# A change to a kernel

A Trainium2 kernel in Tile for eight cores. Each change is traced through the code before it is run; then its result is given, and at the end why.

## The inputs

From the reference program:

~~~python
kernel_name = 'mk_sandwich_d1_jaxref_r8_f4ca7e'
~~~

The reference program's inputs, by name, type and shape, before any split over the cores:

~~~text
L0_attn_x: bfloat16 [8, 512, 128]
L0_attn_w_q: bfloat16 [16, 64, 128]
L0_attn_w_k: bfloat16 [16, 64, 128]
L0_attn_w_v: bfloat16 [16, 64, 128]
L0_attn_w_o: bfloat16 [1024, 128]
L0_ffn_wqkv: bfloat16 [2, 128, 1536]
L0_ffn_q_scale: bfloat16 [2, 64]
L0_ffn_k_scale: bfloat16 [2, 64]
L0_ffn_wo: bfloat16 [2, 512, 128]
L0_ffn_ln_g: bfloat16 [2, 128]
L0_ffn_ln_b: bfloat16 [2, 128]
L0_ffn_w1: bfloat16 [2, 128, 682]
L0_ffn_b1: bfloat16 [2, 682]
L0_ffn_w2: bfloat16 [2, 341, 128]
L0_ffn_b2: bfloat16 [2, 128]
~~~

## The kernel

This version passes the check below.

~~~python
import math
import numpy as np
import ml_dtypes
import concourse.bass as bass
from concourse import mybir
BF = mybir.dt.bfloat16
F32 = mybir.dt.float32
AF = mybir.ActivationFunctionType
OP = mybir.AluOpType
AX = mybir.AxisListType
T = 512
HID = 341
SET_E = "natural_log_exp_and_others"
SET_G = "gelu_and_others"
def input_shard_spec():
    return {"L0_attn_x": (("core_a", "core_b", "hbm"), None, None)}
def _const_mats():
    eye = np.eye(128, dtype=np.float64)
    cen = eye - 1.0 / 128
    cl = cen.copy()
    cl[64:] = 0
    cu = cen.copy()
    cu[:64] = 0
    ones = np.full((128, 128), 1.0 / 128)
    brow = np.zeros((128, 128))
    brow[0] = 1
    brow[32] = 1
    blk = np.zeros((128, 2))
    blk[:64, 0] = 1
    blk[64:, 1] = 1
    key = np.arange(128)[:, None]
    q = np.arange(64)[None, :]
    ok = (key - q >= 0) & (key - q <= 64)
    m = np.where(ok, 0.0, -1e30)
    m_first = np.where(ok & (key >= 64), 0.0, -1e30)
    std = np.concatenate([m, m] * 4, axis=1)
    first = np.concatenate([m_first, m] * 4, axis=1)
    el = eye.copy()
    el[64:] = 0
    eu = eye.copy()
    eu[:64] = 0
    a = np.concatenate([eye, cen, ones, blk], axis=1)
    b = np.concatenate([cl, cu, brow, std, first, el, eu], axis=1)
    return a.astype(ml_dtypes.bfloat16), b.astype(ml_dtypes.bfloat16)
def _rope_tables():
    dh = 64
    half = np.arange(0, dh, 2, dtype=np.float32)
    inv = (1.0 / 10000.0 ** (half / dh)).astype(np.float32)
    t = np.arange(T, dtype=np.float32)
    fr = t[:, None] * inv[None, :]
    fr = np.concatenate([fr, fr], axis=-1).astype(np.float64)
    base = ((half + 0.4 * dh) / (1.4 * dh)).astype(np.float64)
    power = (t.astype(np.float64) - T // 2) / 32.0
    sc = base[None, :] ** power[:, None]
    sc = np.concatenate([sc, sc], axis=-1)
    sgn = np.where(np.arange(dh) < 32, -1.0, 1.0)
    a = np.stack([np.cos(fr) * sc, np.cos(fr) / sc], axis=1)
    b = np.stack([np.sin(fr) * sc * sgn, np.sin(fr) / sc * sgn], axis=1)
    a = a.reshape(4, 128, 2, 64).transpose(1, 0, 2, 3).reshape(128, 512)
    b = b.reshape(4, 128, 2, 64).transpose(1, 0, 2, 3).reshape(128, 512)
    return np.concatenate([a, b], axis=1).astype(np.float32)
def kernel(tc, ins, outs):
    nc = tc.nc
    PS = bass.MemoryType.PSUM
    x = ins["L0_attn_x"]
    out = outs[0]
    ca, cb = _const_mats()
    ca_d = nc.inline_tensor(ca, name="const_a")
    cb_d = nc.inline_tensor(cb, name="const_b")
    rope_d = nc.inline_tensor(_rope_tables(), name="const_rope")
    nosync = mybir.DependencyInfo(mybir.DependencyClass.NoSync, mybir.DependencyReason.DATA)
    with (
        tc.tile_pool(name="cst", bufs=1) as cst,
        tc.tile_pool(name="wk", bufs=4) as wk,
        tc.tile_pool(name="pp", bufs=6) as pp,
        tc.tile_pool(name="psM", bufs=8, space=PS) as psM,
    ):
        phase = {"load": None, "insts": []}
        def new_phase(table):
            ld = nc.scalar.preload_act_table_set(table)
            for i in phase["insts"]:
                tc.add_manual_dep(ld.ins, i.ins.name, nosync, reason="table order")
            phase["load"], phase["insts"] = ld, [ld]
        def act(o, i, f, **kw):
            r = nc.scalar.activation(o, i, f, **kw)
            if phase["load"] is not None:
                tc.add_manual_dep(r.ins, phase["load"].ins.name, nosync, reason="table order")
            phase["insts"].append(r)
            return r
        def M(name="psm"):
            return psM.tile([128, 512], F32, name=name, tag="M")
        xT = cst.tile([128, T], BF, name="xT")
        wT = [cst.tile([128, 1024], BF, name=f"w{i}T") for i in range(3)]
        cat = cst.tile([128, ca_d.shape[1]], BF, name="cat")
        cbt = cst.tile([128, cb_d.shape[1]], BF, name="cbt")
        rope = cst.tile([128, 2, 4, 2, 64], F32, name="rope")
        nc.scalar.dma_start(out=cat[:], in_=ca_d[:, :])
        nc.sync.dma_start_transpose(out=xT[:].unsqueeze(1), in_=x[0])
        for wt, nm in zip(wT, ("L0_attn_w_q", "L0_attn_w_k", "L0_attn_w_v")):
            nc.sync.dma_start_transpose(out=wt[:].unsqueeze(1), in_=ins[nm][:, :, :].flatten_outer_dims())
        new_phase(SET_E)
        eye = cat[:, 0:128]
        cen = cat[:, 128:256]
        ones = cat[:, 256:384]
        blk = cat[:, 384:386]
        cen_l = cbt[:, 0:128]
        cen_u = cbt[:, 128:256]
        brow = cbt[:, 256:384]
        m_std = cbt[:, 384:896]
        m_first = cbt[:, 896:1408]
        eye_l = cbt[:, 1408:1536]
        eye_u = cbt[:, 1536:1664]
        wqkv = cst.tile([128, 2, 1536], BF, name="wqkv")
        qk_s = cst.tile([128, 2, 2, 64], BF, name="qk_s")
        wo1 = cst.tile([128, 8, 128], BF, name="wo1")
        wo = cst.tile([128, 2, 4, 128], BF, name="wo")
        w1 = cst.tile([128, 2, 2 * HID], BF, name="w1")
        w2 = cst.tile([128, 2, 3, 128], BF, name="w2")
        b1r = cst.tile([1, 2, 2 * HID], BF, name="b1r")
        vecs = cst.tile([128, 3, 2], BF, name="vecs")
        w1g = cst.tile([128, 2, 6, 128], BF, name="w1g")
        b1z = cst.tile([128, 2, 6, 128], BF, name="b1z")
        V1 = cst.tile([128, 4, 16, 65], BF, name="V1")
        VO = cst.tile([128, 2, 4, 8, 65], BF, name="VO")
        VE = cst.tile([128, 2, 4, 8, 65], BF, name="VE")
        QK = cst.tile([128, 2, 8, 64 + T], BF, name="QK")
        OTL = cst.tile([128, 2, 4, T], BF, name="OTL")
        UT = cst.tile([128, 2, 3, T], BF, name="UT")
        XS = [cst.tile([128, T + 1], BF, name=f"XS{i}") for i in range(4)]
        eps = cst.tile([128, 1], F32, name="eps")
        lnb = cst.tile([128, 1], F32, name="lnb")
        nc.vector.memset(eps[:], 1e-5)
        mhalf = cst.tile([128, 2], F32, name="mhalf")
        nc.vector.memset(mhalf[:], -0.5)
        nc.vector.memset(lnb[:], 0.5 * 17 * math.log(2.0))
        nc.gpsimd.memset(V1[:, :, :, 64:65], 1.0)
        nc.gpsimd.memset(w2[64:128, :, 2], 0.0)
        for t_ in XS:
            nc.gpsimd.memset(t_[:], 0.0)
        nc.vector.memset(b1z[:], 0.0)
        nc.vector.memset(w1g[:, :, 2:6:3, 85:128], 0.0)
        sp = nc.sync.dma_start
        sp(out=wo1[:], in_=ins["L0_attn_w_o"][:, :].rearrange("(k p) d -> p k d", p=128))
        sp(out=wqkv[:, 0], in_=ins["L0_ffn_wqkv"][0])
        sp(out=cbt[:], in_=cb_d[:, :])
        sp(out=rope[:].rearrange("p a b c d -> p (a b c d)"), in_=rope_d[:, :])
        for i, nm in enumerate(("L0_ffn_q_scale", "L0_ffn_k_scale")):
            sp(out=qk_s[:, :, i, :], in_=ins[nm][:, :].partition_broadcast(128))
        with nc.allow_non_contiguous_dma(reason="small vectors"):
            sp(out=wo[:], in_=ins["L0_ffn_wo"][:, :, :].rearrange("l (k p) d -> p l k d", p=128))
            for i, nm in enumerate(("L0_ffn_ln_g", "L0_ffn_ln_b", "L0_ffn_b2")):
                sp(out=vecs[:, i, :], in_=ins[nm][:, :].rearrange("l p -> p l"), allow_slow_non_contiguous=True)
            sp(out=w1[:], in_=ins["L0_ffn_w1"][:, :, :].rearrange("l c n -> c l n"))
            sp(out=b1r[:], in_=ins["L0_ffn_b1"][:, :].unsqueeze(0))
            for l in range(2):
                sp(out=w2[:, l, 0:2], in_=ins["L0_ffn_w2"][l][0:256].rearrange("(k p) d -> p k d", p=128))
            sp(out=w2[:85, :, 2], in_=ins["L0_ffn_w2"][:, 256:341].rearrange("l p d -> p l d"))
            sp(out=wqkv[:, 1], in_=ins["L0_ffn_wqkv"][1])
        def ln_rs(dps, n):
            sq = wk.tile([128, 256], BF, name="lnsq")
            nc.scalar.activation(sq[:, :n], dps, AF.Square)
            vps = M("varps")
            nc.tensor.matmul(vps[:, :n], lhsT=ones, rhs=sq[:, :n], start=True, stop=True)
            rs = wk.tile([128, 256], F32, name="lnrs")
            act(rs[:, :n], vps[:, :n], AF.Ln, bias=eps[:])
            act(rs[:, :n], rs[:, :n], AF.Exp, scale=-0.5)
            return rs
        xn = cst.tile([128, T], BF, name="xn")
        QT = cst.tile([128, 8, T], BF, name="QT")
        KT = cst.tile([128, 8, T], BF, name="KT")
        OT = cst.tile([128, 8, T], BF, name="OT")
        RL = cst.tile([128, 16 + 16, 4], F32, name="RL")
        x1 = cst.tile([128, T], BF, name="x1")
        x1n = cst.tile([128, 4, 128], BF, name="x1n")
        vecf = cst.tile([128, 3, 2], F32, name="vecf")
        wo1c = cst.tile([128, 8, 128], BF, name="wo1c")
        wsum = cst.tile([128, 8], F32, name="wsum")
        tabA = cst.tile([128, 2, 4, 2, 64], BF, name="tabA")
        tabB = cst.tile([128, 2, 4, 2, 64], BF, name="tabB")
        w2c = cst.tile([128, 3, 128], BF, name="w2c")
        w2s = cst.tile([128, 3], F32, name="w2s")
        mine = cst.tile([128, 4, 128], BF, name="mine")
        every = [cst.tile([128, 8, 256], BF, name=f"every{h}") for h in range(2)]
        st = {"proj": [0, 0], "att": [0] * 4, "step": [0] * 4, "prep": 0}
        def project(h):
            c0 = 256 * h
            cs = slice(c0, c0 + 256)
            dps = M("xps")
            nc.tensor.matmul(dps[:, :256], lhsT=cen, rhs=xT[:, cs], start=True, stop=True)
            rs = ln_rs(dps[:, :256], 256)
            nc.vector.tensor_tensor(xn[:, cs], dps[:, :256], rs[:, :256], OP.mult)
            yield
            k = h
            for qd in range(4):
                for dst, w in ((QT, wT[0]), (KT, wT[1])):
                    ps = M("qkps")
                    p3 = ps[:].rearrange("p (a t) -> p a t", a=2)
                    for i in range(2):
                        p = 2 * qd + i
                        nc.tensor.matmul(p3[:, i, :], lhsT=w[:, p * 128:(p + 1) * 128], rhs=xn[:, cs], start=True, stop=True)
                    k += 1
                    if k % 2 == 0 and h == 0:
                        nc.scalar.activation(dst[:, 2 * qd:2 * qd + 2, cs], p3, AF.Copy)
                    else:
                        nc.vector.tensor_copy(dst[:, 2 * qd:2 * qd + 2, cs], p3)
                if qd % 2 == 0:
                    i = qd // 2
                    for c in (2 * h, 2 * h + 1):
                        ps = M("vps")
                        nc.tensor.matmul(ps[:], lhsT=xn[:, c * 128:(c + 1) * 128], rhs=wT[2][:, i * 512:(i + 1) * 512], start=True, stop=True)
                        src = ps[:].rearrange("p (b d) -> p b d", d=64)
                        if c == 0:
                            nc.scalar.activation(V1[:, c, 8 * i:8 * i + 8, 0:64], src, AF.Copy)
                        else:
                            nc.vector.tensor_copy(V1[:, c, 8 * i:8 * i + 8, 0:64], src)
                st["proj"][h] = qd + 1
                yield
        def norm_O(O, idx, on):
            o3 = O[:, 0:260].rearrange("p (b d) -> p b d", d=65)
            rl = RL[:, idx, :]
            nc.vector.reciprocal(rl.unsqueeze(2), o3[:, :, 64:65])
            nc.vector.tensor_tensor(
                on.rearrange("p (b d) -> p b d", d=64), o3[:, :, 0:64],
                rl.unsqueeze(2).to_broadcast([128, 4, 64]), OP.mult,
            )
        def transposed(on, n):
            tp = psM.tile([128, n, 128], BF, name="otps", tag="M")
            for i in range(n):
                nc.tensor.transpose(tp[:, i, :], on[:, i * 128:(i + 1) * 128], eye)
            return tp
        quads = [(c, qd) for c in range(4) for qd in range(4)]
        def attn_lane():
            while quads:
                c, qd = quads.pop(0)
                while st["proj"][0] <= qd or (c >= 2 and st["proj"][1] <= qd):
                    yield
                cs = slice(c * 128, (c + 1) * 128)
                blocks = list(range(c, -1, -1))
                groups = [blocks[i:i + 2] for i in range(0, len(blocks), 2)]
                Ps = []
                for g in groups:
                    S = [M("Se"), M("So")]
                    n = len(g)
                    for bi, kb in enumerate(g):
                        for j in range(2):
                            for par in range(2):
                                r0 = par * 64
                                nc.tensor.matmul(
                                    S[par][:, (bi * 2 + j) * 128:(bi * 2 + j + 1) * 128],
                                    lhsT=KT[r0:r0 + 64, 2 * qd + j, kb * 128:(kb + 1) * 128],
                                    rhs=QT[r0:r0 + 64, 2 * qd + j, cs],
                                    start=True, stop=True,
                                )
                    P = pp.tile([128, 2, 2, 2, 128], BF, name="P")
                    for par in range(2):
                        act(P[:, par, 0:n].rearrange("p b j q -> p (b j q)"), S[par][:, 0:n * 256], AF.Exp, scale=0.125)
                        if g[0] == c:
                            pv = P[:, par, 0]
                            nc.gpsimd.affine_select(pv, pv, pattern=[[0, 2], [1, 128]], compare_op=OP.is_ge, fill=0.0, base=0, channel_multiplier=-1)
                    Ps.append((g, P))
                    yield
                O = M("O")
                order = [(kb, bi, P) for g, P in Ps for bi, kb in enumerate(g)]
                order = order[1:] + order[:1]
                for ki, (kb, bi, P) in enumerate(order):
                    for j in range(2):
                        for par in range(2):
                            hl = 2 * j + par
                            nc.tensor.matmul(
                                O[:, hl * 65:hl * 65 + 65],
                                lhsT=P[:, par, bi, j, :],
                                rhs=V1[:, kb, 4 * qd + hl, :],
                                start=(ki == 0 and hl == 0), stop=(ki == len(order) - 1),
                                skip_group_check=True,
                            )
                on = wk.tile([128, 256], BF, name="on")
                norm_O(O, 4 * c + qd, on[:])
                yield
                tp = transposed(on, 2)
                nc.vector.tensor_copy(OT[:, 2 * qd:2 * qd + 2, cs], tp[:])
                st["att"][c] += 1
                yield
        def prep_tab(l):
            nc.gpsimd.tensor_tensor(tabA[:, l], rope[:, 0], qk_s[:, l].unsqueeze(1).to_broadcast([128, 4, 2, 64]), OP.mult)
            for hf in range(2):
                o = 32 * hf
                s2 = qk_s[:, l, :, 32 - o:64 - o].unsqueeze(1).to_broadcast([128, 4, 2, 32])
                nc.gpsimd.tensor_tensor(tabB[:, l, :, :, o:o + 32], rope[:, 1, :, :, o:o + 32], s2, OP.mult)
        def prep_ffn(l):
            if l == 0:
                nc.vector.tensor_copy(vecf[:], vecs[:])
            for ag in range(2):
                dst = w1g[:, l, 3 * ag:3 * ag + 3].rearrange("p a b -> p (a b)")[:, 0:HID]
                nc.gpsimd.tensor_scalar(dst, w1[:, l, ag * HID:(ag + 1) * HID], vecf[:, 0, l:l + 1], None, OP.mult)
                bps = M("b1ps")
                nc.tensor.matmul(bps[0:1, 0:HID], lhsT=vecs[:, 1, l:l + 1], rhs=w1[:, l, ag * HID:(ag + 1) * HID], start=True, stop=True)
                full = wk.tile([1, HID], F32, name="b1full")
                nc.vector.tensor_tensor(full[:], bps[0:1, 0:HID], b1r[:, l, ag * HID:(ag + 1) * HID], OP.add)
                bz = b1z[:, l, 3 * ag:3 * ag + 3].rearrange("p a b -> p (a b)")
                nc.vector.tensor_copy(bz[0:1, 0:HID], full[:])
                nc.vector.tensor_tensor(bz[32:33, 0:HID], full[:], bz[0:1, 0:HID], OP.subtract)
                yield
        def prep():
            while st["proj"][1] < 1:
                yield
            nc.gpsimd.memset(VO[:, :, :, :, 64:65], 1.0)
            nc.gpsimd.memset(VE[0:64, :, 0], 0.0)
            nc.gpsimd.memset(QK[:, :, :, 0:64], 0.0)
            nc.vector.tensor_reduce(wsum[:], wo1[:], AX.X, OP.add)
            nc.vector.tensor_scalar(wsum[:], wsum[:], 1.0 / 128, None, OP.mult)
            yield
            nc.gpsimd.tensor_tensor(wo1c[:], wo1[:], wsum[:].unsqueeze(2).to_broadcast([128, 8, 128]), OP.subtract)
            prep_tab(0)
            while st["att"][2] < 2:
                yield
            yield from prep_ffn(0)
            st["prep"] = 1
            yield from prep_ffn(1)
            prep_tab(1)
            st["prep"] = 2
            nc.vector.tensor_reduce(w2s[:], w2[:, 1], AX.X, OP.add)
            nc.vector.tensor_scalar(w2s[:], w2s[:], 1.0 / 128, None, OP.mult)
            yield
            nc.gpsimd.tensor_tensor(w2c[:], w2[:, 1], w2s[:].unsqueeze(2).to_broadcast([128, 3, 128]), OP.subtract)
            yield
            for u in range(4):
                while st["step"][u] < 4:
                    yield
                x1p = psM.tile([128, 128], BF, name="x1p", tag="M")
                h, j = divmod(u, 2)
                while st["step"][2 * h + 1] < 4:
                    yield
                nc.tensor.transpose(x1p[:], x1[:, 256 * h + j:256 * h + 256:2], eye)
                nc.vector.tensor_copy(x1n[:, u], x1p[:])
                yield
        def skew(dst, u, f):
            for hp in range(2):
                r = slice(64 * hp, 64 * hp + 64)
                f(dst[r, u * 128 + hp:u * 128 + hp + 128], r)
        def resid1(u):
            cs = slice(u * 128, (u + 1) * 128)
            n = 128
            ap = M("aps")
            for p in range(8):
                nc.tensor.matmul(ap[:, :n], lhsT=wo1c[:, p, :], rhs=OT[:, p, cs], start=(p == 0), stop=(p == 7))
            rs = ln_rs(ap[:, :n], n)
            t1 = wk.tile([128, 128], BF, name="t1")
            nc.vector.tensor_tensor(t1[:], ap[:, :n], rs[:, :n], OP.mult)
            nc.vector.tensor_tensor(x1[:, cs], t1[:], xT[:, cs], OP.add)
            yield
            dps = M("dps")
            nc.tensor.matmul(dps[:, :n], lhsT=cen, rhs=x1[:, cs], start=True, stop=True)
            rs = ln_rs(dps[:, :n], n)
            skew(XS[0], u, lambda o, r: nc.vector.tensor_tensor(o, dps[r, :n], rs[r, :n], OP.mult))
            yield
        def local_attn(l, u, X, XA):
            c0 = u * 128
            cs = slice(c0, c0 + 128)
            SQ = wk.tile([128, 8, 128], BF, name="SQ")
            for i in range(2):
                sqp = M("sqp")
                for b in range(4):
                    col = i * 512 + b * 128
                    nc.tensor.matmul(sqp[:, b * 128:(b + 1) * 128], lhsT=wqkv[:, l, col:col + 128], rhs=X[:, cs], start=True, stop=True)
                nc.scalar.activation(SQ[:, 4 * i:4 * i + 4].rearrange("p a t -> p (a t)"), sqp[:], AF.Square)
            yield
            vp = M("vp")
            nc.tensor.matmul(vp[:], lhsT=X[:, cs], rhs=wqkv[:, l, 1024:1536], start=True, stop=True)
            ssp = M("ssp")
            for b in range(8):
                nc.tensor.matmul(ssp[:, 2 * b:2 * b + 2], lhsT=SQ[:, b, :], rhs=blk, start=True, stop=True)
            rn = wk.tile([128, 16], F32, name="rn")
            nc.vector.tensor_scalar(rn[:], ssp[:, 0:16], 1e-24, None, OP.max)
            act(rn[:], rn[:], AF.Ln, scale=float(2 ** 17))
            act(rn[:], rn[:], AF.Exp, scale=-0.5, bias=lnb[:])
            nc.scalar.activation(VO[:, l, u, :, 0:64], vp[:].rearrange("p (h d) -> p h d", d=64), AF.Copy)
            nc.sync.dma_start(out=VE[64:128, l, u], in_=VO[0:64, l, u])
            if u < 3:
                nc.sync.dma_start(out=VE[0:64, l, u + 1], in_=VO[64:128, l, u])
            yield
            ms = []
            for i in range(2):
                qp = M("qp")
                nc.tensor.matmul(qp[:], lhsT=X[:, cs], rhs=wqkv[:, l, i * 512:(i + 1) * 512], start=True, stop=True)
                qn = wk.tile([128, 8, 64], BF, name="qn")
                nc.vector.tensor_tensor(qn[:], qp[:].rearrange("p (a d) -> p a d", d=64), rn[:, 8 * i:8 * i + 8].unsqueeze(2).to_broadcast([128, 8, 64]), OP.mult)
                m1 = wk.tile([128, 8, 64], BF, name="m1")
                m2 = wk.tile([128, 8, 64], BF, name="m2")
                nc.vector.tensor_tensor(m1[:], qn[:], tabA[:, l, u, i].unsqueeze(1).to_broadcast([128, 8, 64]), OP.mult)
                for hf in range(2):
                    o = 32 * hf
                    nc.vector.tensor_tensor(m2[:, :, o:o + 32], qn[:, :, 32 - o:64 - o], tabB[:, l, u, i, o:o + 32].unsqueeze(1).to_broadcast([128, 8, 32]), OP.mult)
                ms.append((m1, m2))
                if i == 0:
                    yield
            yield
            for i in range(2):
                tp = M("tp")
                m1f = ms[i][0][:].rearrange("p h d -> p (h d)")
                m2f = ms[i][1][:].rearrange("p h d -> p (h d)")
                for b in range(4):
                    s = slice(b * 128, (b + 1) * 128)
                    nc.tensor.matmul(tp[:, s], lhsT=m1f[:, s], rhs=eye, start=True, stop=False)
                    nc.tensor.matmul(tp[:, s], lhsT=m2f[:, s], rhs=eye, start=False, stop=True)
                nc.scalar.activation(QK[:, l, 4 * i:4 * i + 4, 64 + c0:64 + c0 + 128], tp[:].rearrange("p (b t) -> p b t", b=4), AF.Copy)
            yield
            P = pp.tile([128, 2, 4, 2, 64], BF, name="PL", bufs=3)
            S = [M("Se"), M("So")]
            for par in range(2):
                nc.tensor.matmul(S[par][:], lhsT=eye, rhs=(m_first if u == 0 else m_std), start=True, stop=False, skip_group_check=True)
            for j in range(4):
                for w in range(2):
                    for par in range(2):
                        r0 = par * 64
                        q0 = c0 + w * 64
                        nc.tensor.matmul(
                            S[par][:, (j * 2 + w) * 64:(j * 2 + w + 1) * 64],
                            lhsT=QK[r0:r0 + 64, l, 4 + j, q0:q0 + 128],
                            rhs=QK[r0:r0 + 64, l, j, 64 + q0:128 + q0],
                            start=False, stop=True, skip_group_check=True,
                        )
            for par in range(2):
                act(P[:, par].rearrange("p j w q -> p (j w q)"), S[par][:], AF.Exp, scale=8.0)
            yield
            on = wk.tile([128, 512], BF, name="onl")
            for hh in range(2):
                O = M("OL")
                for w in (1, 0):
                    for j in range(2):
                        for par in range(2):
                            hl = 2 * j + par
                            nc.tensor.matmul(
                                O[w * 64:(w + 1) * 64, hl * 65:hl * 65 + 65],
                                lhsT=P[:, par, 2 * hh + j, w, :],
                                rhs=(VO if w else VE)[:, l, u, 4 * hh + hl, :],
                                start=(hl == 0), stop=True, skip_group_check=True,
                            )
                norm_O(O, 16 + 8 * l + 2 * u + hh, on[:, hh * 256:(hh + 1) * 256])
            yield
            t4 = transposed(on, 4)
            nc.vector.tensor_copy(OTL[:, l, :, cs], t4[:])
            yield
            yp = M("yp")
            n = 128
            nc.tensor.matmul(yp[:, :n], lhsT=eye_l, rhs=X[:, cs], start=True, stop=False)
            nc.tensor.matmul(yp[:, :n], lhsT=eye_u, rhs=X[:, c0 + 1:c0 + 129], start=False, stop=False)
            for p in range(4):
                nc.tensor.matmul(yp[:, :n], lhsT=wo[:, l, p, :], rhs=OTL[:, l, p, cs], start=False, stop=(p == 3))
            skew(XA, u, lambda o, r: nc.vector.tensor_copy(o, yp[r, :n]))
            yield
        def ffn_norm(l, u, XA, hn):
            cs = slice(u * 128, (u + 1) * 128)
            dps = M("fps")
            nc.tensor.matmul(dps[:, :128], lhsT=cen, rhs=XA[:, cs], start=True, stop=True)
            rs = ln_rs(dps[:, :128], 128)
            nc.vector.tensor_tensor(hn[:], dps[:, :128], rs[:, :128], OP.mult)
        def ffn_gate(l, u, hn):
            ps = []
            for ag in (1, 0):
                p = M("gp")
                for ci in range(3):
                    s = slice(ci * 128, (ci + 1) * 128)
                    nc.tensor.matmul(p[:, s], lhsT=b1z[:, l, 3 * ag + ci], rhs=brow, start=True, stop=False)
                    nc.tensor.matmul(p[:, s], lhsT=w1g[:, l, 3 * ag + ci], rhs=hn[:], start=False, stop=True)
                ps.append(p)
            g = wk.tile([128, 384], BF, name="g")
            act(g[:], ps[0][:, 0:384], AF.Gelu)
            nc.vector.tensor_tensor(UT[:, l, :, u * 128:(u + 1) * 128], ps[1][:, 0:384].rearrange("p (a t) -> p a t", a=3), g[:].rearrange("p (a t) -> p a t", a=3), OP.mult)
        def ffn_out(u, XA, XN):
            c0, n = u * 128, 128
            cs = slice(c0, c0 + 128)
            yp = M("y2")
            nc.tensor.matmul(yp[:, :n], lhsT=eye_l, rhs=XA[:, cs], start=True, stop=False)
            nc.tensor.matmul(yp[:, :n], lhsT=eye_u, rhs=XA[:, c0 + 1:c0 + 129], start=False, stop=False)
            for ci in range(3):
                nc.tensor.matmul(yp[:, :n], lhsT=w2[:, 0, ci, :], rhs=UT[:, 0, ci, cs], start=False, stop=(ci == 2))
            skew(XN, u, lambda o, r: nc.vector.tensor_scalar(o, yp[r, :n], vecf[r, 2, 0:1], None, OP.add))
        XB = cst.tile([128, T + 1], BF, name="XB")
        nc.gpsimd.memset(XB[:], 0.0)
        hns = {}
        def gates(l, h):
            new_phase(SET_G)
            for u in (2 * h, 2 * h + 1):
                ffn_gate(l, u, hns[l, u])
            if (l, h) != (1, 1):
                new_phase(SET_E)
        def final(h):
            fp = M("fp")
            b0 = 256 * h
            var = wk.tile([128, 2], F32, name="fvar")
            for j in range(2):
                s = slice(j * 128, (j + 1) * 128)
                nc.tensor.matmul(fp[:, s], lhsT=XB[:, b0 + j:b0 + 256:2], rhs=cen_l, start=True, stop=False)
                nc.tensor.matmul(fp[:, s], lhsT=XB[:, b0 + 1 + j:b0 + 257:2], rhs=cen_u, start=False, stop=False)
                for ci in range(3):
                    nc.tensor.matmul(fp[:, s], lhsT=UT[:, 1, ci, b0 + j:b0 + 256:2], rhs=w2c[:, ci, :], start=False, stop=(ci == 2))
                scr = wk.tile([128, 128], BF, name="scr")
                nc.scalar.activation(scr[:], fp[:, s], AF.Square, accum_out=var[:, j:j + 1])
            nc.gpsimd.tensor_scalar(var[:], var[:], 1.0 / 128, 1e-5, OP.mult, OP.add)
            nc.gpsimd.tensor_tensor(var[:], var[:], mhalf[:], OP.pow)
            for j in range(2):
                s = slice(j * 128, (j + 1) * 128)
                nc.vector.scalar_tensor_tensor(mine[:, 2 * h + j, :], fp[:, s], var[:, j:j + 1], x1n[:, 2 * h + j, :], OP.mult, OP.add)
        def tile_lane(u):
            while st["att"][u] < 4:
                yield
            yield from resid1(u)
            for l in range(2):
                X, XA = XS[2 * l], XS[2 * l + 1]
                yield from local_attn(l, u, X, XA)
                while st["prep"] < l + 1:
                    yield
                hn = wk.tile([128, 128], BF, name="hn", bufs=8)
                hns[l, u] = hn
                ffn_norm(l, u, XA, hn)
                if l == 1:
                    skew(XB, u, lambda o, r: nc.gpsimd.tensor_scalar(o, XA[r, u * 128 + r.start // 64:u * 128 + r.start // 64 + 128], vecf[r, 2, 1:2], None, OP.add))
                ready.add((l, u))
                yield
                while (l, u // 2) not in gated:
                    yield True
                if l == 0:
                    ffn_out(u, XA, XS[2])
                yield
        ready, gated = set(), set()
        def gate_lane():
            for l, h in ((0, 0), (0, 1), (1, 0), (1, 1)):
                while not {(l, 2 * h), (l, 2 * h + 1)} <= ready:
                    yield
                gates(l, h)
                gated.add((l, h))
                yield
        def run(lanes):
            live = list(lanes)
            rounds = 0
            while live:
                rounds += 1
                assert rounds < 2000, st
                for g in list(live):
                    try:
                        next(g)
                    except StopIteration:
                        live.remove(g)
        def counted(u):
            g = tile_lane(u)
            while True:
                if u and st["step"][u - 1] <= st["step"][u]:
                    yield
                    continue
                before = st["att"][u]
                try:
                    r = next(g)
                except StopIteration:
                    st["step"][u] = 10 ** 6
                    return
                if before == 4 and not r:
                    st["step"][u] += 1
                yield
        run([project(0), attn_lane(), attn_lane(), project(1), counted(0), counted(1), counted(2), counted(3), gate_lane(), prep()])
        with tc.collective(replica_groups=[list(range(8))], shared_outs=[e[:] for e in every], sems=2) as cc:
            for h in range(2):
                final(h)
                cc.remote_dma_broadcast_einops(every[h][:], mine[:, 2 * h:2 * h + 2].rearrange("p j d -> p (j d)"), remote_sem=cc.sems[h], repeat="R p f -> S p R f")
                cc.wait_inc(cc.sems[h], 16, acquire=[every[h][:]])
                nc.sync.dma_start(out=out[:, 256 * h:256 * h + 256, :].rearrange("r (p j) d -> p r (j d)", j=2), in_=every[h][:])
~~~

## The check

Each version is built for the chip and then run in the instruction-level simulator with its race detector on. The run must end, and the outputs must be finite and agree with the reference within bounds. A version can fail by a data race, a semaphore race, a deadlock, NaN or inf, wrong values, a read of memory that it has not written, or a refusal by the build. The simulator fills memory that was never written with NaN and refuses most reads of bytes that still belong to an earlier tile. Tile gives a tile its slot at its first write; tiles of one tag take their slots in the order in which the code first writes them, while other ready work may be reordered; a deadlock over slots is found when the kernel is built.

## Change 1, to the kernel above

~~~diff
--- before.py
+++ after.py
@@ -39,7 +39,8 @@
     el[64:] = 0
     eu = eye.copy()
     eu[:64] = 0
-    a = np.concatenate([eye, cen, ones, blk], axis=1)
+    caus = np.where(np.arange(128)[None, :] >= np.arange(128)[:, None], 0.0, -1e30)
+    a = np.concatenate([eye, cen, ones, blk, caus, caus], axis=1)
     b = np.concatenate([cl, cu, brow, std, first, el, eu], axis=1)
     return a.astype(ml_dtypes.bfloat16), b.astype(ml_dtypes.bfloat16)
 def _rope_tables():
@@ -103,6 +104,7 @@
         cen = cat[:, 128:256]
         ones = cat[:, 256:384]
         blk = cat[:, 384:386]
+        caus = cat[:, 386:642]
         cen_l = cbt[:, 0:128]
         cen_u = cbt[:, 128:256]
         brow = cbt[:, 256:384]
@@ -183,6 +185,8 @@
         every = [cst.tile([128, 8, 256], BF, name=f"every{h}") for h in range(2)]
         st = {"proj": [0, 0], "att": [0] * 4, "step": [0] * 4, "prep": 0}
         def project(h):
+            while h and st["proj"][0] < 2:
+                yield
             c0 = 256 * h
             cs = slice(c0, c0 + 256)
             dps = M("xps")
@@ -199,7 +203,7 @@
                         p = 2 * qd + i
                         nc.tensor.matmul(p3[:, i, :], lhsT=w[:, p * 128:(p + 1) * 128], rhs=xn[:, cs], start=True, stop=True)
                     k += 1
-                    if k % 2 == 0 and h == 0:
+                    if k % 2 == 0:
                         nc.scalar.activation(dst[:, 2 * qd:2 * qd + 2, cs], p3, AF.Copy)
                     else:
                         nc.vector.tensor_copy(dst[:, 2 * qd:2 * qd + 2, cs], p3)
@@ -209,7 +213,7 @@
                         ps = M("vps")
                         nc.tensor.matmul(ps[:], lhsT=xn[:, c * 128:(c + 1) * 128], rhs=wT[2][:, i * 512:(i + 1) * 512], start=True, stop=True)
                         src = ps[:].rearrange("p (b d) -> p b d", d=64)
-                        if c == 0:
+                        if c % 2 == 0:
                             nc.scalar.activation(V1[:, c, 8 * i:8 * i + 8, 0:64], src, AF.Copy)
                         else:
                             nc.vector.tensor_copy(V1[:, c, 8 * i:8 * i + 8, 0:64], src)
@@ -241,6 +245,9 @@
                 for g in groups:
                     S = [M("Se"), M("So")]
                     n = len(g)
+                    if g[0] == c:
+                        for par in range(2):
+                            nc.tensor.matmul(S[par][:, 0:256], lhsT=eye, rhs=caus, start=True, stop=False, skip_group_check=True)
                     for bi, kb in enumerate(g):
                         for j in range(2):
                             for par in range(2):
@@ -249,14 +256,12 @@
                                     S[par][:, (bi * 2 + j) * 128:(bi * 2 + j + 1) * 128],
                                     lhsT=KT[r0:r0 + 64, 2 * qd + j, kb * 128:(kb + 1) * 128],
                                     rhs=QT[r0:r0 + 64, 2 * qd + j, cs],
-                                    start=True, stop=True,
+                                    start=(g[0] != c and bi == 0 and j == 0), stop=True,
+                                    skip_group_check=True,
                                 )
                     P = pp.tile([128, 2, 2, 2, 128], BF, name="P")
                     for par in range(2):
                         act(P[:, par, 0:n].rearrange("p b j q -> p (b j q)"), S[par][:, 0:n * 256], AF.Exp, scale=0.125)
-                        if g[0] == c:
-                            pv = P[:, par, 0]
-                            nc.gpsimd.affine_select(pv, pv, pattern=[[0, 2], [1, 128]], compare_op=OP.is_ge, fill=0.0, base=0, channel_multiplier=-1)
                     Ps.append((g, P))
                     yield
                 O = M("O")
@@ -301,7 +306,7 @@
                 nc.vector.tensor_tensor(bz[32:33, 0:HID], full[:], bz[0:1, 0:HID], OP.subtract)
                 yield
         def prep():
-            while st["proj"][1] < 1:
+            while st["proj"][1] < 4:
                 yield
             nc.gpsimd.memset(VO[:, :, :, :, 64:65], 1.0)
             nc.gpsimd.memset(VE[0:64, :, 0], 0.0)
@@ -556,7 +561,7 @@
                 if before == 4 and not r:
                     st["step"][u] += 1
                 yield
-        run([project(0), attn_lane(), attn_lane(), project(1), counted(0), counted(1), counted(2), counted(3), gate_lane(), prep()])
+        run([project(0), attn_lane(), attn_lane(), attn_lane(), project(1), counted(0), counted(1), counted(2), counted(3), gate_lane(), prep()])
         with tc.collective(replica_groups=[list(range(8))], shared_outs=[e[:] for e in every], sems=2) as cc:
             for h in range(2):
                 final(h)
~~~

### Trace

1. Hunks in diff order.
- `_const_mats`: `a` gains `caus, caus`, so `cat` goes from 386 to 642 columns (+512 bytes per partition).
- `caus = cat[:, 386:642]`: a new view of `cat`.
- `project`: h=1 holds back until `st["proj"][0]` is 2.
- `k % 2 == 0` and `c % 2 == 0`: some evacuations in project(1) move from VectorE to ScalarE.
- `attn_lane`: a mask matmul into `S[par][:, 0:256]`, new `start` flags on the score matmuls, and `affine_select` removed.
- `prep`: its gate moves from `st["proj"][1] < 1` to `< 4`.
- `run`: a third `attn_lane()` (tags P, on, M).

2. Mask shape and sense. `eye` is `[128,128]` and `caus` is `[128,256]`, so the output is 256 fp32 columns, half a bank. The columns are 386 = 128·3+2 up to 642, the end of `a`, and `cat` is sized by `ca_d.shape[1]`. The row is the key (stationary KT) and the column is the query. `caus` is 0 where column ≥ row, otherwise -1e30. The old select kept `-key + q >= 0`, the same set. After `scale=0.125` the exponent is about -1.25e29, so exp gives 0. Every diagonal column keeps its own key, so the sum is positive. `cat` is loaded by `nc.scalar.dma_start(out=cat[:], ...)` before any use.

3. Do the accumulate flags leave stale sums? For c=1 the group is [1,0]. The mask matmul with `start=True` clears the bits of the whole bank on all quadrants and writes columns 0..255. bi=0, j=0,1 add onto columns 0..255. bi=1 hits columns 256..511 with the bits clear and overwrites. For c=3 the second group is [1,0], with g[0]=1≠3. There `start` is true only at bi=0, j=0, which clears the bank, and columns 128..511 are then overwritten. The Trainium skill's PSUM page states exactly this: a matmul without `first_mm` overwrites where the bit is clear. par 0 and par 1 have separate banks, so each bank receives only one of the two 64-row tiles, and the full-height mask matmul precedes them in the same queue. This is sound.

4. Space. With 32-byte rounding per tile, cst comes to about 147360 bytes. wk is 4·10944 + 8·256 = 45824. pp is 6·2048 + 3·2048 = 18432. The sum is 211616 against about 208 KiB, leaving about 1,200 bytes. It fits.

5. Slots. A lane holds at most two P tiles (c=2 or 3), so three lanes hold 6, and `pp` has `bufs=6`. `on` has at most 3 live of 4. S, O and tp are each written and consumed inside one step, so tag M with 8 banks is not held across yields. No slot cycle shows here.

6. The evacuations now on ScalarE read PSUM and write SBUF bf16, which is legal, and their destination slices are unchanged.

7. Does the later `prep` still write its tiles before the tile lanes read them? Tracing order is decided by `run`, one `next` per generator per round. The order is p0, A, B, C, p1, counted(0..3), gate, prep.
- R1: p0 writes `xn` and yields. A, B, C pop (0,0), (0,1), (0,2) and wait. p1 waits.
- R2: p0 sets proj[0]=1. A does S/P. p1 sees 1 < 2 and waits.
- R3: proj[0]=2. A does O. B does S/P. p1 passes its gate and does `xn`.
- R4: proj[0]=3. A finishes, att[0]=1. B does O. C does S/P. proj[1]=1.
- R5: proj[0]=4. A pops (0,3) and does S/P. B finishes, att[0]=2. C does O. proj[1]=2.
- R6: p0 stops. A does O. B pops (1,0). C finishes, att[0]=3. proj[1]=3.
- R7: A finishes, att[0]=4. B does O. C pops (1,1). p1 does qd=3, so proj[1]=4. Then counted(0) runs.

8. What counted(0) does in R7. `before = st["att"][0]` is 4 and `next(g)` leaves `while st["att"][u] < 4`, entering `resid1(0)`. Up to its first yield that traces `lhsT=wo1c[:, p, :], rhs=OT[:, p, cs]` for p=0..7. prep is last in the round. Until R6 it sat in `while st["proj"][1] < 4`. In R7 it leaves that loop, traces the memsets and `wsum`, and yields. The only writer of `wo1c`, `nc.gpsimd.tensor_tensor(wo1c[:], wo1[:], ...)`, stands after that yield and is traced in R8.

9. Could something else write `wo1c` earlier, or reorder the write ahead? Its other mentions are the `cst.tile` line and the read in `resid1`; no memset covers it. Dependencies come from traced access order, so the R7 read has no earlier write to depend on, and the R8 write becomes a later write against that read, ordered behind it. The tile also has no first write, hence no slot, when the read is traced.

10. Comparison with the earlier gate: p1 ran `xn` in R1 and reached proj[1]=1 in R2, prep passed in R2 and wrote `wo1c` in R3, several rounds before att[0] could be 4. The delay of project(1), the stricter gate and the third lane together remove that lead.

11. Remaining prep writes. The memsets of `VO`, `VE` and `QK` come in R7, and `prep_tab(0)` in R8 at the end of the round. counted(0) does the second part of `resid1` in R8, and `local_attn` begins in R9, so those tiles come in time. Only `wo1c` is read early, and only by u=0: later lanes start after R8.

12. Weighing. The mask, flags, space and slots hold. The eight matmuls of `resid1(0)` read all of `wo1c` before any write, on every schedule, since trace order is fixed. The forecast is a read of never-written memory, caught either as a read of a tile without data or as NaN fill entering `aps`; the read itself comes first.

Verdict before the run: it reads memory that it has not written, or goes out of bounds (chance of passing: 4 in 100).

### Result

The version read memory that it had not written, or went out of bounds.

~~~text
concourse.bass_interp.WorkerFailure: Worker process crashed during simulation: 1 (exit code 1), 2 (exit code 1), 3 (exit code 1), 4 (exit code 1), 5 (exit code 1), 6 (exit code 1), 7 (exit code 1), 8 (exit code 1)
Worker 1 raised RuntimeError: Attempt to read data for sbuf tensor wo1c_177 (id: 44) accessed memory that's uninitialized
(The other workers' errors are in this exception's `raised`, and on stderr.)
~~~

## Trying a fix

Step 8 found this fault: the uninitialized `wo1c_177` that worker 1 reports is the tile `resid1(0)` reads in R7, one round before `prep` writes it in R8. The repair tried here traces that write before R7; a gate of 2 lets `prep` through in R5 and writes in R6.

~~~diff
--- before.py
+++ after.py
@@ -307,5 +307,5 @@
                 yield
         def prep():
-            while st["proj"][1] < 4:
+            while st["proj"][1] < 2:
                 yield
             nc.gpsimd.memset(VO[:, :, :, :, 64:65], 1.0)
~~~

`proj[1]` reaches 2 in R5, so the memsets and `wsum` are traced there and `wo1c` in R6, before `counted(0)` in R7. No tile is added, so space stays at the traced total. `prep` then waits for `att[2]` as before, so the later writes keep their rounds. The margin is one round, but trace order is fixed. The remaining risk is a fault in the mask matmuls or the third lane that the crash hid. Chance of passing: 90 in 100.

The patched version passed the check.

The run confirms the earlier gate: `wo1c` is now traced before its first read, and no second fault showed; the patched version was not run on a chip. The patch cures the fault and adds no wait to a Python lane; Tile can now make the matmuls wait for the write of `wo1c`. It gives up part of the stricter `prep` gate, 2 instead of 4. The order still rests on a lead of one round, which another lane change could remove. The mask matmuls and the third lane passed only together.

## Why change 1 failed

Dependencies follow emission order: a read emitted before the tile's only write cannot wait for that write, and the write can only be ordered after the read.

In the first kernel prep passed its gate in round 2 and wrote in round 3, while `att[0]` reached 4 only in round 8. That lead, and no Python wait of `counted(0)` on `prep`, put the write ahead of the read in emission order.

A chip would be harmed: the code makes TensorE multiply by leftover SBUF bytes, giving a wrong `x1` (not run).

The trace in hindsight. The forecast was right, by the real cause. Steps 7 and 8 decided it by counting rounds; recounted, they hold, as does the space sum in step 4. Step 10 names the third lane with the two gates; by the count, two lanes would bring `att[0]` to 4 in round 8, still before prep's write in that round, so the delay of project(1) and `< 4` suffice (not run). Step 12 left open how the checker would object; the message settles it as a read of uninitialized memory. The patched version keeps the mask matmuls and the third lane and passed, which supports steps 3 and 5.

To carry over. When a change moves the gate of a Python lane that emits setup writes, or speeds up or delays the lanes around it, recount the rounds until every first write is emitted before its first read. An order that rests only on a lead in rounds needs that recount.
